# A change to a kernel

A Trainium2 kernel in Tile. Each change is traced through the code before it is run; then its result is given, and at the end why.

## The inputs

From the reference program:

~~~python
kernel_name = 'mk_adj_seq_d1_adj_256_870abe'
def setup_inputs(seed: int = 0):
    np.random.seed(seed)
    _w = jnp.asarray
    def _rec_inputs():
        import jax
        import jax.numpy as jnp
        _gk = jax.random.key(seed)
        x = -9.806e-05 + 1 * jax.random.normal(jax.random.fold_in(_gk, 1), (16, 1024, 256), jnp.float32)
        _a = jax.random.bernoulli(jax.random.fold_in(_gk, 2), 0.00390625, (1024, 1024))
        _a = jnp.logical_or(_a, jnp.swapaxes(_a, -1, -2))
        _a = jnp.logical_or(_a, jnp.eye(1024, dtype=bool))
        _af = _a.astype(jnp.float32)
        _af = _af * jax.random.uniform(jax.random.fold_in(_gk, 3), (1024, 1024), jnp.float32, 0.05, 0.189921)
        adj = _af
        return x, adj
    x, adj = _rec_inputs()
    def _L0_gnn_setup():
        import jax, jax.numpy as jnp
        import numpy as np
        B, C, D = (16, 128, 256)
        key = jax.random.key(seed)
        ks = jax.random.split(key, 12)
        s = 0.05
        return {'h_t': jax.random.normal(ks[0], (B, C, D), jnp.float32), 'A_a': jax.random.normal(ks[1], (C, C), jnp.float32) * s, 'A_m': jax.random.normal(ks[2], (C, C), jnp.float32) * s, 'W1': jax.random.normal(ks[3], (2 * D, D), jnp.float32) * s, 'b1': jax.random.normal(ks[4], (D,), jnp.float32) * s, 'W2': jax.random.normal(ks[5], (D, 1), jnp.float32) * s, 'b2': jax.random.normal(ks[6], (1,), jnp.float32) * s, 'Wa': jax.random.normal(ks[7], (D, D), jnp.float32) * s, 'ba': jax.random.normal(ks[8], (D,), jnp.float32) * s, 'Wm': jax.random.normal(ks[9], (D, D), jnp.float32) * s, 'bm': jax.random.normal(ks[10], (D,), jnp.float32) * s, 'beta1': jnp.float32(1.0), 'beta2': jnp.float32(1.0), 'beta3': jnp.float32(1.0)}
    _L0_gnn_all = _L0_gnn_setup()
    _L0_gnn_in = {k: v for k, v in _L0_gnn_all.items() if k in ('W1', 'b1', 'W2', 'b2', 'Wa', 'ba', 'Wm', 'bm', 'beta1', 'beta2', 'beta3', )}
    del _L0_gnn_all
    return {
        "x": x,
        "adj": adj,
        "L0_gnn_W1": _L0_gnn_in["W1"],
        "L0_gnn_b1": _L0_gnn_in["b1"],
        "L0_gnn_W2": _L0_gnn_in["W2"],
        "L0_gnn_b2": _L0_gnn_in["b2"],
        "L0_gnn_Wa": _L0_gnn_in["Wa"],
        "L0_gnn_ba": _L0_gnn_in["ba"],
        "L0_gnn_Wm": _L0_gnn_in["Wm"],
        "L0_gnn_bm": _L0_gnn_in["bm"],
        "L0_gnn_beta1": _L0_gnn_in["beta1"],
        "L0_gnn_beta2": _L0_gnn_in["beta2"],
        "L0_gnn_beta3": _L0_gnn_in["beta3"],
    }
~~~

## The kernel

This version passes the check below.

~~~python
from contextlib import ExitStack
import concourse.bass as bass
import concourse.tile as tile
from concourse import bass_isa, mybir
from concourse._compat import with_exitstack
from concourse.masks import make_identity
FP = mybir.dt.float32
FR = mybir.dt.float32r
I32 = mybir.dt.int32
AF = mybir.ActivationFunctionType
ALU = mybir.AluOpType
AX = mybir.AxisListType
P = 128
@with_exitstack
def kernel_body(
    ctx: ExitStack,
    tc: tile.TileContext,
    x: bass.AP,
    xT: bass.AP,
    adj: bass.AP,
    adjT: bass.AP,
    W1: bass.AP,
    b1: bass.AP,
    W2: bass.AP,
    b2: bass.AP,
    Wa: bass.AP,
    ba: bass.AP,
    Wm: bass.AP,
    bm: bass.AP,
    beta1: bass.AP,
    beta2: bass.AP,
    beta3: bass.AP,
    out: bass.AP,
):
    nc = tc.nc
    B, N, D = x.shape
    NT = N // P
    DC = D // P
    GB = 4
    NG = B // GB
    GD = GB * D
    W = 64
    NW = P // W
    TW = 5
    E = TW * P
    S = 24
    RC = 5 + S
    BIG = float(N * N)
    assert D == 256 and DC == 2 and NW == 2 and S % 8 == 0
    const = ctx.enter_context(tc.tile_pool(name="const", bufs=1))
    dram = ctx.enter_context(tc.tile_pool(name="dram", bufs=1, space=bass.MemoryType.DRAM))
    table = [dram.tile([N, 2 * GD], FP, name=f"table{g}") for g in range(NG)]
    who = [dram.tile([P, E], FP, name=f"who{w}") for w in range(NT * NW)]
    adj_flat = adjT.rearrange("v (u one) -> (v u) one", one=1)
    x_rows = x.rearrange("b n d -> n b d")
    xT_rows = xT.rearrange("b (c p) n -> p (b c) n", p=P)
    def load_rows(src, n, name):
        t = const.tile([P, n], FP, name=name)
        nc.scalar.dma_start(t, bass.AP(tensor=src.tensor, offset=src.offset, ap=[[0, P], [1, n]]))
        return t
    def load_weights(src, name):
        t = const.tile([P, DC, D], FP, name=name)
        nc.scalar.dma_start(t, src.rearrange("(c p) k -> p c k", p=P))
        return t
    w_u = load_weights(W1[0:D], "w_u")
    w_v = load_weights(W1[D:2 * D], "w_v")
    b1_b = load_rows(b1, D, "b1_b")
    w2_b = load_rows(W2, D, "w2_b")
    b2_b = load_rows(b2, 1, "b2_b")
    def iota(shape, pattern, base, step, name):
        t = const.tile(shape, FP, name=name)
        nc.gpsimd.iota(t, pattern=pattern, base=base, channel_multiplier=step,
                       allow_small_or_imprecise_dtypes=True)
        return t
    ident = const.tile([P, P], FP, name="ident")
    make_identity(nc, ident)
    ones = const.tile([P, 2], FP, name="ones")
    nc.vector.memset(ones[:, 0:1], 1.0)
    nc.vector.memset(ones[:, 1:2], -1.0)
    ukey = const.tile([P, N], FP, name="ukey")
    nc.vector.tensor_tensor_scan(ukey, ones[:, 0:1].to_broadcast([P, N]), ones[:, 1:2].to_broadcast([P, N]),
                                 float(N + 1), ALU.mult, ALU.add)
    slot = iota([P, E], [[1, E]], 0, 0, "slot")
    slot_of = iota([P, TW], [[P, TW]], 0, 1, "slot_of")
    nth = iota([P, S], [[1, S]], 0, 0, "nth")
    place = iota([P, W], [[1, W]], 0, 0, "place")
    row = iota([P, 1], [[0, 1]], 0, 1, "row")
    row_of = iota([P, NW, 2, W], [[W, NW], [0, 2], [1, W]], 0, 0, "row_of")
    mine = const.tile([P, NW, P], FP, name="mine")
    nc.vector.tensor_scalar(mine, row_of.rearrange("p w t v -> p w (t v)"), row, None, ALU.is_equal)
    before = const.tile([P, NW, P], FP, name="before")
    nc.vector.tensor_scalar(before, row_of.rearrange("p w t v -> p w (t v)"), row, None, ALU.is_gt)
    swap = const.tile([P, P], FR, name="swap")
    far = iota([P, NW, W], [[-W, NW], [1, W]], W, 0, "far")
    nc.vector.tensor_scalar(swap, far.rearrange("p w v -> p (w v)"), row, None, ALU.is_equal)
    late = const.tile([P, 1], FP, name="late")
    nc.vector.tensor_scalar(late, row, float(W), None, ALU.is_ge)
    nc.vector.tensor_scalar(before[:, 1, :], before[:, 1, :], late, None, ALU.mult)
    ahead = const.tile([P, NW, W], FP, name="ahead")
    for w in range(NW):
        nc.vector.tensor_copy(ahead[:, w, :], before[:, w, :W])
    uidx = const.tile([P, NT * NW, TW], I32, name="uidx")
    vidx = const.tile([P, NT * NW, TW], I32, name="vidx")
    val = const.tile([P, NT * NW, TW], FP, name="val")
    onehot = const.tile([P, NT * NW, TW, W], mybir.dt.bfloat16, name="onehot")
    thr = const.tile([P, NT], FP, name="thr")
    rest = const.tile([P, NT], FP, name="rest")
    nc.gpsimd.memset(val, 0.0)
    turns = const.tile([P, NT + 1], I32, name="turns")
    main = ctx.enter_context(ExitStack())
    gat = main.enter_context(tc.tile_pool(name="gat", bufs=1))
    one = main.enter_context(tc.tile_pool(name="one", bufs=1))
    big = main.enter_context(tc.tile_pool(name="big", bufs=2))
    pvp = main.enter_context(tc.tile_pool(name="pvp", bufs=NT))
    wk = main.enter_context(tc.tile_pool(name="wk", bufs=3))
    psc = main.enter_context(tc.tile_pool(name="psc", bufs=2, space=bass.MemoryType.PSUM))
    psa = main.enter_context(tc.tile_pool(name="psa", bufs=1, space=bass.MemoryType.PSUM))
    psm = main.enter_context(tc.tile_pool(name="psm", bufs=2, space=bass.MemoryType.PSUM))
    def small(name):
        return psm.tile([P, 512], FP, name="misc")
    def aside(vt):
        return psc.tile([P, GD], FP, name="pc") if vt < EARLY else small("pl")
    def lists(vt):
        key = big.tile([P, N], FP, name="key", bufs=2)
        nc.sync.dma_start(key, adjT[vt * P:(vt + 1) * P, :])
        yield
        R = wk.tile([P, RC], FP, name="R", bufs=2)
        top = R[:, 5:5 + S]
        count = wk.tile([P, 1], FP, name="count", bufs=2)
        unread = one.tile([P, N], mybir.dt.bfloat16, name="unread")
        nc.vector.scalar_tensor_tensor(key, key, 0.0, ukey, ALU.not_equal, ALU.mult)
        nc.scalar.activation(unread, key, AF.Sign, accum_out=count)
        for s in range(0, S, 8):
            yield
            nc.vector.max(top[:, s:s + 8], key)
            if s + 8 < S:
                nc.vector.scalar_tensor_tensor(key, key, top[:, s + 7:s + 8], key, ALU.is_lt, ALU.mult)
        used = wk.tile([P, S], FP, name="used", bufs=2)
        nc.vector.tensor_scalar(used, top, 0.0, None, ALU.is_gt, ALU.add, accum_out=R[:, 0:1])
        nc.vector.memset(R[:, 1:2], 0.0)
        nc.vector.tensor_scalar(R[:, 2:3], row, float(N), float(vt * P * N), ALU.mult, ALU.add)
        nc.vector.memset(R[:, 3:4], 1.0)
        nc.vector.scalar_tensor_tensor(R[:, 4:5], late, -float(W), row, ALU.mult, ALU.add)
        yield
        pw = aside(vt)
        for w in range(NW):
            nc.tensor.matmul(pw[:, w * RC:(w + 1) * RC], mine[:, w, :], R, start=True, stop=True)
        for w in range(NW):
            nc.tensor.matmul(pw[:, NW * RC + w:NW * RC + w + 1], before[:, w, :], R[:, 0:1], start=True, stop=True)
        nc.tensor.matmul(pw[:, NW * RC + NW:NW * RC + NW + 1], ahead.rearrange("p w v -> p (w v)"), R[:, 0:1],
                         start=True, stop=True)
        yield
        Rw = wk.tile([P, NW * RC + NW + 1], FP, name="Rw", bufs=2)
        nc.scalar.copy(Rw, pw[:, :NW * RC + NW + 1])
        held = wk.tile([P, 1], FP, name="held", bufs=2)
        nc.vector.tensor_scalar(held, Rw[:, NW * RC + NW:], -1.0, float(E), ALU.mult, ALU.add)
        nc.vector.tensor_scalar(held, held, 0.0, R[:, 0:1], ALU.max, ALU.min)
        nc.vector.tensor_tensor(rest[:, vt:vt + 1], count, held, ALU.subtract)
        none = wk.tile([P, 1], FP, name="none", bufs=2)
        nc.vector.tensor_scalar(none, held, 0.0, float(N + 1), ALU.is_equal, ALU.mult)
        nc.vector.tensor_scalar(held, held, -1.0, None, ALU.add)
        last = wk.tile([P, 1], FP, name="last", bufs=2)
        nc.vector.scalar_tensor_tensor(used, nth, held, top, ALU.is_equal, ALU.mult, accum_out=last)
        nc.vector.tensor_tensor(thr[:, vt:vt + 1], last, none, ALU.add)
        for w in range(NW):
            i = vt * NW + w
            Rv = Rw[:, w * RC:(w + 1) * RC]
            first = Rw[:, NW * RC + w:NW * RC + w + 1]
            nc.vector.tensor_tensor(Rv[:, 0:1], Rv[:, 0:1], first, ALU.add)
            nc.vector.tensor_copy(Rv[:, 1:2], first)
            early = wk.tile([P, E], FP, name="early", bufs=1)
            nc.vector.tensor_scalar(early, slot, Rv[:, 0:1], None, ALU.is_lt)
            mark = big.tile([P, E], FR, name="made", bufs=1)
            nc.vector.scalar_tensor_tensor(mark, slot, first, early, ALU.is_ge, ALU.mult)
            yield
            nc.sync.dma_start(who[i], mark.bitcast(FP))
            pe = aside(vt)
            for j in range(TW):
                nc.tensor.matmul(pe[:, j * RC:(j + 1) * RC], mark[0:W, j * P:(j + 1) * P].bitcast(FP), Rv[0:W, :],
                                 start=True, stop=True)
            yield
            L = wk.tile([P, TW, RC], FP, name="L", bufs=2)
            nc.scalar.copy(L, pe[:, :TW * RC].rearrange("p (j r) -> p j r", r=RC))
            s_of = wk.tile([P, TW], FP, name="s_of", bufs=2)
            nc.vector.tensor_tensor(s_of, slot_of, L[:, :, 1], ALU.subtract)
            eq = wk.tile([P, TW, S], FP, name="eq", bufs=2)
            nc.vector.tensor_tensor(eq, nth.unsqueeze(1).to_broadcast([P, TW, S]),
                                    s_of.unsqueeze(2).to_broadcast([P, TW, S]), ALU.is_equal)
            nc.vector.tensor_tensor(eq, eq, L[:, :, 5:], ALU.mult)
            k_of = wk.tile([P, TW], FP, name="k_of", bufs=2)
            nc.vector.tensor_reduce(k_of, eq, AX.X, ALU.add)
            nc.vector.tensor_scalar(uidx[:, i, :], k_of, -1.0, float(N), ALU.mult, ALU.add)
            nc.vector.tensor_tensor(k_of, L[:, :, 2], k_of, ALU.subtract)
            nc.vector.scalar_tensor_tensor(k_of, L[:, :, 3], -BIG, k_of, ALU.mult, ALU.add)
            nc.vector.tensor_scalar(vidx[:, i, :], k_of, BIG + N, None, ALU.add)
            nc.vector.tensor_tensor(onehot[:, i], place.unsqueeze(1).to_broadcast([P, TW, W]),
                                    L[:, :, 4:5].to_broadcast([P, TW, W]), ALU.is_equal)
            yield
            for j in range(TW):
                nc.gpsimd.indirect_dma_start(
                    out=val[:, i, j:j + 1], out_offset=None, in_=adj_flat,
                    in_offset=bass.IndirectOffsetOnAxis(ap=vidx[:, i, j:j + 1], axis=0),
                    bounds_check=N * N - 1, oob_is_err=False)
    def count_rest():
        longest = const.tile([P, NT], FP, name="longest")
        nc.gpsimd.partition_all_reduce(longest, rest, P, bass_isa.ReduceOp.max)
        most = const.tile([P, 1], FP, name="most")
        nc.vector.tensor_reduce(most, longest, AX.X, ALU.max)
        nc.vector.tensor_copy(turns[:, :NT], longest)
        nc.vector.tensor_copy(turns[:, NT:], most)
    due = {}
    def after(step, f):
        due.setdefault(step, []).append(f)
    pv, hTs = {}, {}
    def load_hT(k):
        g, nt = divmod(k, NT)
        if g < NG:
            hTs[k] = big.tile([P, GB, DC, P], FP, name="hT")
            nc.sync.dma_start(hTs[k].rearrange("p b c n -> p (b c) n"),
                              xT_rows[:, g * GB * DC:(g + 1) * GB * DC, nt * P:(nt + 1) * P])
    def rows(k):
        g, nt = divmod(k, NT)
        step = yield
        load_hT(k + 1)
        nc.scalar.dma_start(table[g][nt * P:(nt + 1) * P, GD:].rearrange("n (b d) -> n b d", b=GB),
                            x_rows[nt * P:(nt + 1) * P, g * GB:(g + 1) * GB, :])
        hT = hTs.pop(k)
        tab = big.tile([P, GD], FP, name="tab")
        for h in range(2):
            c = slice(2 * h * D, (2 * h + 2) * D)
            for wt in (w_u, w_v):
                p = small("p")
                for bb in range(2):
                    for i in range(DC):
                        nc.tensor.matmul(p[:, bb * D:(bb + 1) * D], hT[:, 2 * h + bb, i, :], wt[:, i, :],
                                         start=(i == 0), stop=(i == DC - 1))
                if wt is w_u:
                    nc.scalar.copy(tab[:, c], p)
                    if h == 1:
                        after(step + 1, lambda: nc.sync.dma_start(table[g][nt * P:(nt + 1) * P, :GD], tab))
                else:
                    def keep(h=h, c=c, p=p):
                        if h == 0:
                            pv[k] = pvp.tile([P, GD], FP, name="pv")
                        nc.vector.tensor_tensor(pv[k][:, c].rearrange("p (b d) -> p b d", b=2),
                                                p.rearrange("p (b d) -> p b d", b=2),
                                                b1_b.unsqueeze(1).to_broadcast([P, 2, D]), ALU.add)
                    after(step + 1, keep)
                if h == 0 or wt is w_u:
                    step = yield
    cuts = {}
    def halves(k):
        top = one.tile([P, GD], FR, name="top")
        nc.scalar.copy(top, pv[k])
        yield
        X = cuts[k] = big.tile([P, NW, GD], FR, name="X")
        low = one.tile([P, GD], FR, name="low")
        nc.vector.tensor_tensor(low, pv[k], top.bitcast(FP), ALU.subtract)
        for w in range(NW):
            s = slice(w * W, (w + 1) * W)
            nc.scalar.copy(X[s, w, :], pv[k][s])
            yield
        for h in range(2):
            c = slice(2 * h * D, (2 * h + 2) * D)
            pl = small("pl")
            nc.tensor.matmul(pl, swap, low[:, c], start=True, stop=True)
            for w in range(NW):
                s = slice((1 - w) * W, (2 - w) * W)
                nc.scalar.copy(X[s, w, c], pl[s])
            yield
        del pv[k]
    NF = 5
    fetched = []
    for i in range(NF):
        t = gat.tile([P, 2 * GD], FP, name=f"fetched{i}")
        nc.gpsimd.memset(t, 0.0)
        fetched.append(t)
    def chain(*gens):
        for gen in gens:
            yield from gen
    EARLY = 4
    engines = mybir.EngineType
    main.enter_context(tc.manual_schedule(
        engines={engines.PE, engines.DVE, engines.Activation, engines.Pool, engines.SP}))
    def do(step):
        for f in due.pop(step, ()):
            f()
    pair = [lists(0), lists(1)]
    next(pair[0])
    load_hT(0)
    next(pair[1])
    all_rows = chain(*[rows(k) for k in range(NG * NT)])
    next(all_rows)
    made = 2
    parts = None
    m = -4 * NT
    while m < 0 or any(pair):
        if m < 0:
            all_rows.send(m - 10)
        if m == 5 - 4 * NT:
            parts = halves(0)
        if parts:
            next(parts, None)
        for i in range(2):
            if pair[i] and not (m < 2 - 4 * NT and i == 1) and next(pair[i], 0) == 0:
                pair[i] = lists(made) if made < EARLY else None
                made += 1
                if pair[i]:
                    next(pair[i])
        do(m - 10)
        m += 1
    do(m - 10)
    w_a = load_weights(Wa, "w_a")
    w_m = load_weights(Wm, "w_m")
    bias = load_rows(bm, D, "bias")
    ba_b = load_rows(ba, D, "ba_b")
    be1 = load_rows(beta1, 1, "be1")
    be2 = load_rows(beta2, 1, "be2")
    be3 = load_rows(beta3, 1, "be3")
    nc.vector.tensor_scalar(ba_b, ba_b, be2, None, ALU.mult)
    nc.vector.scalar_tensor_tensor(bias, bias, be3, ba_b, ALU.mult, ALU.add)
    nc.vector.tensor_scalar(w_a, w_a, be2, None, ALU.mult)
    nc.vector.tensor_scalar(w_m, w_m, be3, None, ALU.mult)
    T = TW * NW
    BS = NG * NT
    def where(n):
        k, s = divmod(n, T)
        g, vt = divmod(k, NT)
        w, j = divmod(s, TW)
        return k, g, vt, w, j
    marks, pcs, accs, hbs, LTs, lefts = {}, {}, {}, {}, {}, {}
    def fetch(n):
        k, g, vt, w, j = where(n)
        nc.gpsimd.indirect_dma_start(
            out=fetched[n % NF], out_offset=None, in_=table[g],
            in_offset=bass.IndirectOffsetOnAxis(ap=uidx[:, vt * NW + w, j:j + 1], axis=0),
            bounds_check=N - 1, oob_is_err=False)
    def load_mark(q):
        marks[q] = big.tile([P, E], FR, name="mark")
        nc.sync.dma_start(marks[q].bitcast(FP), who[q % (NT * NW)])
    def expand(n):
        k, g, vt, w, j = where(n)
        pcs[n] = psc.tile([P, GD], FP, name="pc")
        for h in range(2):
            c = slice(2 * h * D, (2 * h + 2) * D)
            nc.tensor.matmul(pcs[n][:, c], marks[n // TW][:, j * P:(j + 1) * P], cuts[k][:, w, c],
                             start=True, stop=True)
    def left_adj(n):
        k, g, vt, w, j = where(n)
        i = vt * NW + w
        lefts[n] = wk.tile([P, GB, 2, W], FP, name="left")
        nc.scalar.activation(lefts[n][:, :, w, :], onehot[:, i, j, :].unsqueeze(1).to_broadcast([P, GB, W]),
                             AF.Copy, scale=val[:, i, j:j + 1])
    def gate(n):
        k, g, vt, w, j = where(n)
        t = big.tile([P, GB, D], FP, name="t")
        nc.vector.tensor_tensor(t, fetched[n % NF][:, :GD].rearrange("p (b d) -> p b d", b=GB),
                                pcs.pop(n).rearrange("p (b d) -> p b d", b=GB), ALU.add)
        sc = wk.tile([P, GB], FP, name="sc")
        for b in range(GB):
            nc.vector.scalar_tensor_tensor(t[:, b, :], t[:, b, :], 0.0, w2_b,
                                           ALU.max, ALU.mult, accum_out=sc[:, b:b + 1])
        gt = wk.tile([P, GB], FP, name="gt")
        nc.scalar.activation(gt, sc, AF.Sigmoid, bias=b2_b)
        for b in range(GB):
            nc.scalar.activation(lefts[n][:, b, 1 - w, :], lefts[n][:, b, w, :], AF.Copy, scale=gt[:, b:b + 1])
    def aggregate(n):
        k, g, vt, w, j = where(n)
        if j == 0:
            accs[n // TW] = psa.tile([P, GB, D], FP, name="acc")
        left, f = lefts.pop(n), fetched[n % NF]
        for b in range(GB):
            nc.tensor.matmul(accs[n // TW][:, b, :], left[:, b].rearrange("p k v -> p (k v)"),
                             f[:, GD + b * D:GD + (b + 1) * D],
                             start=(j == 0 and b % 2 == 0), stop=(j == TW - 1), skip_group_check=True)
    def window_end(q, step):
        k, w = divmod(q, NW)
        ev = one.tile([P, GB, D], FP, name="ev")
        nc.scalar.copy(ev, accs.pop(q))
        m0, a0 = w * W, (1 - w) * W
        def times_h():
            nc.vector.tensor_tensor(ev[m0:m0 + W], ev[m0:m0 + W], hbs[k][m0:m0 + W], ALU.mult)
        after(step + 1, times_h)
        def turn_over():
            if w == 0:
                LTs[k] = one.tile([P, GB * DC, 2, P], FP, name="LT")
            LT = LTs[k]
            for q in range(2):
                pt = small("pt")
                for i in range(4):
                    b, c = divmod(q * 4 + i, DC)
                    nc.tensor.transpose(pt[:, i * P:(i + 1) * P], ev[:, b, c * P:(c + 1) * P], ident)
                src = pt.rearrange("p (i s) -> p i s", i=4)
                nc.scalar.copy(LT[:, q * 4:q * 4 + 4, 0, w * W:(w + 1) * W], src[:, :, m0:m0 + W])
                nc.scalar.copy(LT[:, q * 4:q * 4 + 4, 1, w * W:(w + 1) * W], src[:, :, a0:a0 + W])
        return turn_over
    def block_end(k, step):
        g, vt = divmod(k, NT)
        hb = hbs[k]
        after(step + 1, lambda: nc.vector.scalar_tensor_tensor(
            hb, hb, be1, bias.unsqueeze(1).to_broadcast([P, GB, D]), ALU.mult, ALU.add))
        for h in range(2):
            pz = small("pz")
            for bb in range(2):
                b = 2 * h + bb
                for i, wt in enumerate((w_m, w_a)):
                    for c in range(DC):
                        nc.tensor.matmul(pz[:, bb * D:(bb + 1) * D], LTs[k][:, b * DC + c, i, :], wt[:, c, :],
                                         start=(i == 0 and c == 0), stop=(i == 1 and c == DC - 1))
                if bb == 0:
                    step = yield
            def add(h=h, pz=pz):
                nc.vector.tensor_tensor(hb[:, 2 * h:2 * h + 2, :], pz.rearrange("p (b d) -> p b d", b=2),
                                        hb[:, 2 * h:2 * h + 2, :], ALU.add)
            after(step + 1, add)
            if h == 1:
                after(step + 2, lambda: nc.sync.dma_start(
                    out[g * GB:(g + 1) * GB, vt * P:(vt + 1) * P, :].rearrange("b p d -> p b d"), hb))
            step = yield
        del hbs[k], LTs[k]
    more = chain(*[lists(vt) for vt in range(EARLY, NT)])
    turn = end = parts = None
    pieces = 4 * NT
    load_mark(0)
    load_mark(1)
    for n in range(2):
        expand(n)
    left_adj(0)
    for n in range(NF):
        fetch(n)
    total = BS * T
    for n in range(total + T):
        k, s = divmod(n, T)
        g, vt = divmod(k, NT)
        if s == 0:
            if k < BS:
                hbs[k] = big.tile([P, GB, D], FP, name="h_blk")
                nc.sync.dma_start(hbs[k], x_rows[vt * P:(vt + 1) * P, g * GB:(g + 1) * GB, :])
            parts = halves(k + 1) if k + 1 < BS else None
        if n % TW == TW - 2 and n + TW < total:
            load_mark(n // TW + 1)
        if 1 <= n <= total:
            aggregate(n - 1)
            if n - 1 + NF < total:
                fetch(n - 1 + NF)
        if n < total:
            gate(n)
            if n + 1 < total:
                left_adj(n + 1)
        do(n)
        if n % TW == 0 and 1 <= n <= total:
            turn = window_end(n // TW - 1, n)
        if n < total:
            next(more, None)
        if s in (2, 8) and turn:
            turn()
            turn = None
        if s == 3 and k > 0:
            end = block_end(k - 1, n)
            next(end)
        elif s in (4, 5, 6) and k > 0:
            end.send(n)
            if s == 6:
                next(end, None)
        if parts and s >= 1:
            next(parts, None)
        if pieces < 4 * min(g + 2, NG) * NT and (s in (0, 1, 7, 9) or s == 8 and vt % 2):
            pieces += 1
            try:
                all_rows.send(n)
            except StopIteration:
                pass
        if n + 2 < total:
            expand(n + 2)
        if n == 60:
            count_rest()
    assert not due and next(more, None) is None
    main.close()
    any_left = nc.values_load(turns[0:1, NT:NT + 1], min_val=0, max_val=N,
                              skip_runtime_bounds_check_because="a count of at most N")
    with tc.If(any_left > 0):
        with ExitStack() as s2:
            fb = s2.enter_context(tc.tile_pool(name="fb", bufs=1))
            fw = s2.enter_context(tc.tile_pool(name="fw", bufs=2))
            fps = s2.enter_context(tc.tile_pool(name="fps", bufs=1, space=bass.MemoryType.PSUM))
            for vt in range(NT):
                hb = fb.tile([P, B, D], FP, name="fb_h")
                nc.sync.dma_start(hb, x_rows[vt * P:(vt + 1) * P, :, :])
                pvb = fb.tile([P, B, D], FP, name="fb_pv")
                for b in range(B):
                    hT = fw.tile([P, DC, P], FP, name="fb_hT")
                    nc.sync.dma_start(hT, xT_rows[:, b * DC:(b + 1) * DC, vt * P:(vt + 1) * P])
                    pp = fps.tile([P, D], FP, name="fb_pp")
                    for c in range(DC):
                        nc.tensor.matmul(pp, hT[:, c, :], w_v[:, c, :], start=(c == 0), stop=(c == DC - 1))
                    nc.vector.tensor_tensor(pvb[:, b, :], pp, b1_b, ALU.add)
                adj_b = fb.tile([P, N], FP, name="fb_adj")
                nc.sync.dma_start(adj_b, adjT[vt * P:(vt + 1) * P, :])
                key = fb.tile([P, N], FP, name="fb_key")
                nc.vector.scalar_tensor_tensor(key, adj_b, 0.0, ukey, ALU.not_equal, ALU.mult)
                nc.vector.scalar_tensor_tensor(key, key, thr[:, vt:vt + 1], key, ALU.is_lt, ALU.mult)
                am = fb.tile([P, 2, B, D], FP, name="fb_am")
                nc.vector.memset(am, 0.0)
                f = fb.tile([P, 2 * GD], FP, name="fb_f")
                nc.vector.memset(f, 0.0)
                n_turns = nc.values_load(turns[0:1, vt:vt + 1], min_val=0, max_val=N,
                                         skip_runtime_bounds_check_because="a count of at most N")
                with tc.For_i(0, n_turns, 1):
                    top = fw.tile([P, 8], FP, name="fb_top")
                    nc.vector.max(top, key)
                    idx = fw.tile([P, 1], I32, name="fb_idx")
                    nc.vector.tensor_scalar(idx, top[:, 0:1], -1.0, float(N), ALU.mult, ALU.add)
                    v1 = fw.tile([P, 1], FP, name="fb_val")
                    pick = fw.tile([P, N], FP, name="fb_pick", bufs=1)
                    nc.vector.scalar_tensor_tensor(pick, ukey, top[:, 0:1], adj_b, ALU.is_equal, ALU.mult,
                                                   accum_out=v1)
                    nc.vector.scalar_tensor_tensor(key, key, top[:, 0:1], key, ALU.is_lt, ALU.mult)
                    for g in range(NG):
                        nc.gpsimd.indirect_dma_start(
                            out=f, out_offset=None, in_=table[g],
                            in_offset=bass.IndirectOffsetOnAxis(ap=idx, axis=0),
                            bounds_check=N - 1, oob_is_err=False)
                        sc = fw.tile([P, GB], FP, name="fb_sc")
                        for b in range(GB):
                            hid = fw.tile([P, D], FP, name="fb_hid")
                            nc.vector.tensor_tensor(hid, f[:, b * D:(b + 1) * D], pvb[:, g * GB + b, :], ALU.add)
                            nc.vector.scalar_tensor_tensor(hid, hid, 0.0, w2_b, ALU.max, ALU.mult,
                                                           accum_out=sc[:, b:b + 1])
                        wt = fw.tile([P, GB], FP, name="fb_wt")
                        nc.scalar.activation(wt, sc, AF.Sigmoid, bias=b2_b)
                        nc.vector.tensor_scalar(wt, wt, v1, None, ALU.mult)
                        for b in range(GB):
                            hu = f[:, GD + b * D:GD + (b + 1) * D]
                            gb = g * GB + b
                            nc.vector.scalar_tensor_tensor(am[:, 0, gb, :], hu, v1, am[:, 0, gb, :],
                                                           ALU.mult, ALU.add)
                            nc.vector.scalar_tensor_tensor(am[:, 1, gb, :], hu, wt[:, b:b + 1], am[:, 1, gb, :],
                                                           ALU.mult, ALU.add)
                nc.vector.tensor_tensor(am[:, 0], am[:, 0], hb, ALU.mult)
                ob = out[:, vt * P:(vt + 1) * P, :].rearrange("b p d -> p b d")
                nc.sync.dma_start(hb, ob)
                for b in range(B):
                    pt = fps.tile([P, 2, DC, P], FP, name="fb_pt")
                    lt = fw.tile([P, 2, DC, P], FP, name="fb_lt")
                    for k in range(2):
                        for c in range(DC):
                            nc.tensor.transpose(pt[:, k, c, :], am[:, k, b, c * P:(c + 1) * P], ident)
                    nc.vector.tensor_copy(lt, pt)
                    pz = fps.tile([P, D], FP, name="fb_pz")
                    for k, w in enumerate((w_m, w_a)):
                        for c in range(DC):
                            nc.tensor.matmul(pz, lt[:, k, c, :], w[:, c, :],
                                             start=(k == 0 and c == 0), stop=(k == 1 and c == DC - 1))
                    nc.vector.tensor_tensor(hb[:, b, :], pz, hb[:, b, :], ALU.add)
                nc.sync.dma_start(ob, hb)
_W = ["W1", "b1", "W2", "b2", "Wa", "ba", "Wm", "bm", "beta1", "beta2", "beta3"]
_OUTS = [((16, 1024, 256), "float32")]
def kernel(**inputs):
    import numpy as _np
    import concourse.bacc as _bacc
    import concourse.tile as _tile
    from concourse import mybir as _mybir
    from concourse.bass_utils import run_bass_kernel_spmd as _run
    nc = _bacc.Bacc("TRN2", target_bir_lowering=False, num_devices=1)
    x, adj = _np.asarray(inputs["x"]), _np.asarray(inputs["adj"])
    laid = {"x": x, "xT": x.transpose(0, 2, 1), "adj": adj, "adjT": adj.T}
    for name in _W:
        a = _np.asarray(inputs["L0_gnn_" + name])
        laid[name] = a if name in ("W1", "Wa", "Wm") else a.reshape(-1)
    arrays, args = {}, []
    for name, a in laid.items():
        a = _np.ascontiguousarray(a)
        arrays[f"in_{name}_dram"] = a
        args.append(nc.dram_tensor(f"in_{name}_dram", a.shape, _mybir.dt.from_np(a.dtype), kind="ExternalInput").ap())
    for i, (shape, dtype) in enumerate(_OUTS):
        dt = _mybir.dt.from_np(_np.dtype(dtype))
        args.append(nc.dram_tensor(f"out_{i}_dram", shape, dt, kind="ExternalOutput").ap())
    with _tile.TileContext(nc) as tc:
        kernel_body(tc, *args)
    r = _run(nc, [arrays], core_ids=[0])
    return r.results[0]["out_0_dram"]
~~~

## The check

Each version is built for the chip and then run in the instruction-level simulator with its race detector on. The run must end, and the outputs must be finite and agree with the reference within bounds. A version can fail by a data race, a semaphore race, a deadlock, NaN or inf, wrong values, a read of memory that it has not written, or a refusal by the build. The simulator fills memory that was never written with NaN and refuses most reads of bytes that still belong to an earlier tile. Tile gives a tile its slot at its first write; tiles of one tag take their slots in the order in which the code first writes them, while other ready work may be reordered; a deadlock over slots is found when the kernel is built. The race detector takes semaphore waits and drains, with what follows from them, as order. Queue order serves between TensorE's matmuls and transposes, except in the row-tile case below; on another engine it does not order a compute instruction's write after an earlier compute instruction's read, whatever the distance. It also counts as data races, when nothing orders them, two engines on one PSUM bank and 32-partition quadrant, reads included; two matmuls from different row tiles of one tiling mode into one bank and quadrant; and two Pool instructions in which different Q7 cores both read or both write the same 16 partitions, the cores being counted from each operand's start partition. A wait on an engine's compute instruction covers its earlier compute instructions. Most reads of SBUF or PSUM bytes last written under another tensor's name are refused, padding included.

## Change 1, to the kernel above

~~~diff
--- before.py
+++ after.py
@@ -3,7 +3,6 @@
 import concourse.tile as tile
 from concourse import bass_isa, mybir
 from concourse._compat import with_exitstack
-from concourse.masks import make_identity
 FP = mybir.dt.float32
 FR = mybir.dt.float32r
 I32 = mybir.dt.int32
@@ -50,7 +49,7 @@
     const = ctx.enter_context(tc.tile_pool(name="const", bufs=1))
     dram = ctx.enter_context(tc.tile_pool(name="dram", bufs=1, space=bass.MemoryType.DRAM))
     table = [dram.tile([N, 2 * GD], FP, name=f"table{g}") for g in range(NG)]
-    who = [dram.tile([P, E], FP, name=f"who{w}") for w in range(NT * NW)]
+    who = [dram.tile([W, E], FP, name=f"who{w}") for w in range(NT * NW)]
     adj_flat = adjT.rearrange("v (u one) -> (v u) one", one=1)
     x_rows = x.rearrange("b n d -> n b d")
     xT_rows = xT.rearrange("b (c p) n -> p (b c) n", p=P)
@@ -67,38 +66,38 @@
     b1_b = load_rows(b1, D, "b1_b")
     w2_b = load_rows(W2, D, "w2_b")
     b2_b = load_rows(b2, 1, "b2_b")
-    def iota(shape, pattern, base, step, name):
-        t = const.tile(shape, FP, name=name)
-        nc.gpsimd.iota(t, pattern=pattern, base=base, channel_multiplier=step,
-                       allow_small_or_imprecise_dtypes=True)
-        return t
-    ident = const.tile([P, P], FP, name="ident")
-    make_identity(nc, ident)
-    ones = const.tile([P, 2], FP, name="ones")
+    def fixed(shape, name, dt=FP):
+        return const.tile(shape, dt, name=name)
+    ones = fixed([P, 2], "ones")
     nc.vector.memset(ones[:, 0:1], 1.0)
     nc.vector.memset(ones[:, 1:2], -1.0)
-    ukey = const.tile([P, N], FP, name="ukey")
+    ukey = fixed([P, N], "ukey")
     nc.vector.tensor_tensor_scan(ukey, ones[:, 0:1].to_broadcast([P, N]), ones[:, 1:2].to_broadcast([P, N]),
                                  float(N + 1), ALU.mult, ALU.add)
-    slot = iota([P, E], [[1, E]], 0, 0, "slot")
-    slot_of = iota([P, TW], [[P, TW]], 0, 1, "slot_of")
-    nth = iota([P, S], [[1, S]], 0, 0, "nth")
-    place = iota([P, W], [[1, W]], 0, 0, "place")
-    row = iota([P, 1], [[0, 1]], 0, 1, "row")
-    row_of = iota([P, NW, 2, W], [[W, NW], [0, 2], [1, W]], 0, 0, "row_of")
-    mine = const.tile([P, NW, P], FP, name="mine")
-    nc.vector.tensor_scalar(mine, row_of.rearrange("p w t v -> p w (t v)"), row, None, ALU.is_equal)
-    before = const.tile([P, NW, P], FP, name="before")
-    nc.vector.tensor_scalar(before, row_of.rearrange("p w t v -> p w (t v)"), row, None, ALU.is_gt)
-    swap = const.tile([P, P], FR, name="swap")
-    far = iota([P, NW, W], [[-W, NW], [1, W]], W, 0, "far")
-    nc.vector.tensor_scalar(swap, far.rearrange("p w v -> p (w v)"), row, None, ALU.is_equal)
-    late = const.tile([P, 1], FP, name="late")
+    upto = fixed([P, E], "upto")
+    nc.vector.tensor_scalar(upto, ukey[:, :E], -1.0, float(N), ALU.mult, ALU.add)
+    rows32 = fixed([P, 32], "rows32")
+    nc.vector.transpose(rows32, upto[:, :32])
+    row = rows32[:, 0:1]
+    for q in range(1, P // 32):
+        sl = slice(32 * q, 32 * q + 32)
+        nc.vector.tensor_scalar(row[sl], row[sl], float(32 * q), None, ALU.add)
+    late = fixed([P, 1], "late")
     nc.vector.tensor_scalar(late, row, float(W), None, ALU.is_ge)
-    nc.vector.tensor_scalar(before[:, 1, :], before[:, 1, :], late, None, ALU.mult)
-    ahead = const.tile([P, NW, W], FP, name="ahead")
+    soon = fixed([P, 1], "soon")
+    nc.vector.tensor_scalar(soon, row, float(W), None, ALU.is_lt)
+    ahead = fixed([P, P], "ahead")
+    nc.vector.tensor_scalar(ahead[:, :W], upto[:, :W], row, None, ALU.is_gt)
+    nc.vector.tensor_scalar(ahead[:, W:], upto[:, W:P], row, late, ALU.is_gt, ALU.mult)
+    slot_of = fixed([P, NW, TW], "slot_of")
     for w in range(NW):
-        nc.vector.tensor_copy(ahead[:, w, :], before[:, w, :W])
+        nc.vector.tensor_scalar(slot_of[:, w, :], upto[:, :TW], float(P), row, ALU.mult, ALU.add)
+    swap = fixed([P, P], "swap", FR)
+    for w in range(NW):
+        nc.vector.tensor_scalar(swap[:, w * W:(w + 1) * W], upto[:, (1 - w) * W:(2 - w) * W], row, None, ALU.is_equal)
+    ident = fixed([P, P], "ident")
+    nc.vector.tensor_scalar(ident, upto[:, :P], row, None, ALU.is_equal)
+    slot, nth, place = upto, upto[:, :S], upto[:, :W]
     uidx = const.tile([P, NT * NW, TW], I32, name="uidx")
     vidx = const.tile([P, NT * NW, TW], I32, name="vidx")
     val = const.tile([P, NT * NW, TW], FP, name="val")
@@ -137,73 +136,69 @@
                 nc.vector.scalar_tensor_tensor(key, key, top[:, s + 7:s + 8], key, ALU.is_lt, ALU.mult)
         used = wk.tile([P, S], FP, name="used", bufs=2)
         nc.vector.tensor_scalar(used, top, 0.0, None, ALU.is_gt, ALU.add, accum_out=R[:, 0:1])
-        nc.vector.memset(R[:, 1:2], 0.0)
         nc.vector.tensor_scalar(R[:, 2:3], row, float(N), float(vt * P * N), ALU.mult, ALU.add)
         nc.vector.memset(R[:, 3:4], 1.0)
         nc.vector.scalar_tensor_tensor(R[:, 4:5], late, -float(W), row, ALU.mult, ALU.add)
         yield
         pw = aside(vt)
-        for w in range(NW):
-            nc.tensor.matmul(pw[:, w * RC:(w + 1) * RC], mine[:, w, :], R, start=True, stop=True)
-        for w in range(NW):
-            nc.tensor.matmul(pw[:, NW * RC + w:NW * RC + w + 1], before[:, w, :], R[:, 0:1], start=True, stop=True)
-        nc.tensor.matmul(pw[:, NW * RC + NW:NW * RC + NW + 1], ahead.rearrange("p w v -> p (w v)"), R[:, 0:1],
-                         start=True, stop=True)
-        yield
-        Rw = wk.tile([P, NW * RC + NW + 1], FP, name="Rw", bufs=2)
-        nc.scalar.copy(Rw, pw[:, :NW * RC + NW + 1])
+        nc.tensor.matmul(pw[:, 0:1], ahead, R[:, 0:1], start=True, stop=True)
+        yield
+        first = R[:, 1:2]
+        nc.vector.tensor_copy(first, pw[:, 0:1])
         held = wk.tile([P, 1], FP, name="held", bufs=2)
-        nc.vector.tensor_scalar(held, Rw[:, NW * RC + NW:], -1.0, float(E), ALU.mult, ALU.add)
+        nc.vector.tensor_scalar(held, first, -1.0, float(E), ALU.mult, ALU.add)
         nc.vector.tensor_scalar(held, held, 0.0, R[:, 0:1], ALU.max, ALU.min)
+        nc.vector.tensor_tensor(R[:, 0:1], R[:, 0:1], first, ALU.add)
         nc.vector.tensor_tensor(rest[:, vt:vt + 1], count, held, ALU.subtract)
+        early = wk.tile([P, E], FP, name="early", bufs=1)
+        nc.vector.tensor_scalar(early, slot, R[:, 0:1], None, ALU.is_lt)
         none = wk.tile([P, 1], FP, name="none", bufs=2)
         nc.vector.tensor_scalar(none, held, 0.0, float(N + 1), ALU.is_equal, ALU.mult)
         nc.vector.tensor_scalar(held, held, -1.0, None, ALU.add)
+        mark = big.tile([P, E], FP, name="made", bufs=2)
+        nc.vector.scalar_tensor_tensor(mark, slot, first, early, ALU.is_ge, ALU.mult)
         last = wk.tile([P, 1], FP, name="last", bufs=2)
         nc.vector.scalar_tensor_tensor(used, nth, held, top, ALU.is_equal, ALU.mult, accum_out=last)
         nc.vector.tensor_tensor(thr[:, vt:vt + 1], last, none, ALU.add)
-        for w in range(NW):
-            i = vt * NW + w
-            Rv = Rw[:, w * RC:(w + 1) * RC]
-            first = Rw[:, NW * RC + w:NW * RC + w + 1]
-            nc.vector.tensor_tensor(Rv[:, 0:1], Rv[:, 0:1], first, ALU.add)
-            nc.vector.tensor_copy(Rv[:, 1:2], first)
-            early = wk.tile([P, E], FP, name="early", bufs=1)
-            nc.vector.tensor_scalar(early, slot, Rv[:, 0:1], None, ALU.is_lt)
-            mark = big.tile([P, E], FR, name="made", bufs=1)
-            nc.vector.scalar_tensor_tensor(mark, slot, first, early, ALU.is_ge, ALU.mult)
-            yield
-            nc.sync.dma_start(who[i], mark.bitcast(FP))
-            pe = aside(vt)
-            for j in range(TW):
-                nc.tensor.matmul(pe[:, j * RC:(j + 1) * RC], mark[0:W, j * P:(j + 1) * P].bitcast(FP), Rv[0:W, :],
-                                 start=True, stop=True)
-            yield
-            L = wk.tile([P, TW, RC], FP, name="L", bufs=2)
-            nc.scalar.copy(L, pe[:, :TW * RC].rearrange("p (j r) -> p j r", r=RC))
-            s_of = wk.tile([P, TW], FP, name="s_of", bufs=2)
-            nc.vector.tensor_tensor(s_of, slot_of, L[:, :, 1], ALU.subtract)
-            eq = wk.tile([P, TW, S], FP, name="eq", bufs=2)
-            nc.vector.tensor_tensor(eq, nth.unsqueeze(1).to_broadcast([P, TW, S]),
-                                    s_of.unsqueeze(2).to_broadcast([P, TW, S]), ALU.is_equal)
-            nc.vector.tensor_tensor(eq, eq, L[:, :, 5:], ALU.mult)
-            k_of = wk.tile([P, TW], FP, name="k_of", bufs=2)
-            nc.vector.tensor_reduce(k_of, eq, AX.X, ALU.add)
-            nc.vector.tensor_scalar(uidx[:, i, :], k_of, -1.0, float(N), ALU.mult, ALU.add)
-            nc.vector.tensor_tensor(k_of, L[:, :, 2], k_of, ALU.subtract)
-            nc.vector.scalar_tensor_tensor(k_of, L[:, :, 3], -BIG, k_of, ALU.mult, ALU.add)
-            nc.vector.tensor_scalar(vidx[:, i, :], k_of, BIG + N, None, ALU.add)
-            nc.vector.tensor_tensor(onehot[:, i], place.unsqueeze(1).to_broadcast([P, TW, W]),
-                                    L[:, :, 4:5].to_broadcast([P, TW, W]), ALU.is_equal)
-            yield
+        yield
+        RR = wk.tile([P, NW, RC], FP, name="RR", bufs=2)
+        for w, mine in enumerate((soon, late)):
+            nc.vector.tensor_scalar(RR[:, w, :], R, mine, None, ALU.mult)
+            nc.sync.dma_start(who[vt * NW + w], mark[w * W:(w + 1) * W])
+        pe = aside(vt)
+        for j in range(TW):
+            nc.tensor.matmul(pe[:, j * NW * RC:(j + 1) * NW * RC], mark[:, j * P:(j + 1) * P],
+                             RR.rearrange("p w r -> p (w r)"), start=True, stop=True)
+        yield
+        M = NW * TW
+        L = wk.tile([P, M, RC], FP, name="L", bufs=2)
+        nc.scalar.copy(L.rearrange("p (w j) r -> p w j r", w=NW),
+                       pe[:, :M * RC].rearrange("p (j w r) -> p w j r", w=NW, r=RC))
+        s_of = wk.tile([P, M], FP, name="s_of", bufs=2)
+        nc.vector.tensor_tensor(s_of, slot_of.rearrange("p w j -> p (w j)"), L[:, :, 1], ALU.subtract)
+        eq = wk.tile([P, M, S], FP, name="eq", bufs=1)
+        nc.vector.tensor_tensor(eq, nth.unsqueeze(1).to_broadcast([P, M, S]),
+                                s_of.unsqueeze(2).to_broadcast([P, M, S]), ALU.is_equal)
+        nc.vector.tensor_tensor(eq, eq, L[:, :, 5:], ALU.mult)
+        k_of = wk.tile([P, M], FP, name="k_of", bufs=2)
+        nc.vector.tensor_reduce(k_of, eq, AX.X, ALU.add)
+        sl = slice(vt * NW, (vt + 1) * NW)
+        nc.vector.tensor_scalar(uidx[:, sl].rearrange("p w j -> p (w j)"), k_of, -1.0, float(N), ALU.mult, ALU.add)
+        nc.vector.tensor_tensor(k_of, L[:, :, 2], k_of, ALU.subtract)
+        nc.vector.scalar_tensor_tensor(k_of, L[:, :, 3], -BIG, k_of, ALU.mult, ALU.add)
+        nc.vector.tensor_scalar(vidx[:, sl].rearrange("p w j -> p (w j)"), k_of, BIG + N, None, ALU.add)
+        yield
+        nc.vector.tensor_tensor(onehot[:, sl].rearrange("p w j v -> p (w j) v"),
+                                place.unsqueeze(1).to_broadcast([P, M, W]),
+                                L[:, :, 4:5].to_broadcast([P, M, W]), ALU.is_equal)
+        for i in range(vt * NW, (vt + 1) * NW):
             for j in range(TW):
                 nc.gpsimd.indirect_dma_start(
                     out=val[:, i, j:j + 1], out_offset=None, in_=adj_flat,
                     in_offset=bass.IndirectOffsetOnAxis(ap=vidx[:, i, j:j + 1], axis=0),
                     bounds_check=N * N - 1, oob_is_err=False)
+    longest = const.tile([P, NT], FP, name="longest")
     def count_rest():
-        longest = const.tile([P, NT], FP, name="longest")
-        nc.gpsimd.partition_all_reduce(longest, rest, P, bass_isa.ReduceOp.max)
         most = const.tile([P, 1], FP, name="most")
         nc.vector.tensor_reduce(most, longest, AX.X, ALU.max)
         nc.vector.tensor_copy(turns[:, :NT], longest)
@@ -226,10 +221,19 @@
                             x_rows[nt * P:(nt + 1) * P, g * GB:(g + 1) * GB, :])
         hT = hTs.pop(k)
         tab = big.tile([P, GD], FP, name="tab")
-        for h in range(2):
-            c = slice(2 * h * D, (2 * h + 2) * D)
-            for wt in (w_u, w_v):
-                p = small("p")
+        def keep(c, p):
+            if c.start == 0:
+                pv[k] = pvp.tile([P, GD], FP, name="pv")
+            m = (c.stop - c.start) // D
+            nc.vector.tensor_tensor(pv[k][:, c].rearrange("p (b d) -> p b d", b=m),
+                                    p.rearrange("p (b d) -> p b d", b=m),
+                                    b1_b.unsqueeze(1).to_broadcast([P, m, D]), ALU.add)
+        for wt in (w_u, w_v):
+            for h in range(2):
+                c = slice(2 * h * D, (2 * h + 2) * D)
+                if wt is w_v and g == 0 and h == 0:
+                    both = psa.tile([P, GD], FP, name="acc")
+                p = both[:, c] if wt is w_v and g == 0 else small("p")
                 for bb in range(2):
                     for i in range(DC):
                         nc.tensor.matmul(p[:, bb * D:(bb + 1) * D], hT[:, 2 * h + bb, i, :], wt[:, i, :],
@@ -238,14 +242,10 @@
                     nc.scalar.copy(tab[:, c], p)
                     if h == 1:
                         after(step + 1, lambda: nc.sync.dma_start(table[g][nt * P:(nt + 1) * P, :GD], tab))
-                else:
-                    def keep(h=h, c=c, p=p):
-                        if h == 0:
-                            pv[k] = pvp.tile([P, GD], FP, name="pv")
-                        nc.vector.tensor_tensor(pv[k][:, c].rearrange("p (b d) -> p b d", b=2),
-                                                p.rearrange("p (b d) -> p b d", b=2),
-                                                b1_b.unsqueeze(1).to_broadcast([P, 2, D]), ALU.add)
-                    after(step + 1, keep)
+                elif g:
+                    after(step + 1, lambda c=c, p=p: keep(c, p))
+                elif h == 1:
+                    after(step + 1, lambda both=both: keep(slice(0, GD), both))
                 if h == 0 or wt is w_u:
                     step = yield
     cuts = {}
@@ -291,36 +291,42 @@
     next(pair[1])
     all_rows = chain(*[rows(k) for k in range(NG * NT)])
     next(all_rows)
-    made = 2
+    made, at = 2, 0
     parts = None
-    m = -4 * NT
-    while m < 0 or any(pair):
-        if m < 0:
-            all_rows.send(m - 10)
-        if m == 5 - 4 * NT:
+    OP = 4 * NT
+    for m in range(OP):
+        all_rows.send(m - OP - 10)
+        if m == 5:
             parts = halves(0)
         if parts:
             next(parts, None)
-        for i in range(2):
-            if pair[i] and not (m < 2 - 4 * NT and i == 1) and next(pair[i], 0) == 0:
+        for _ in range((m + 1) * 9 * EARLY // OP - m * 9 * EARLY // OP):
+            i = at % 2 if pair[at % 2] else (at + 1) % 2
+            at += 1
+            if pair[i] and next(pair[i], 0) == 0:
                 pair[i] = lists(made) if made < EARLY else None
                 made += 1
                 if pair[i]:
                     next(pair[i])
-        do(m - 10)
-        m += 1
-    do(m - 10)
-    w_a = load_weights(Wa, "w_a")
-    w_m = load_weights(Wm, "w_m")
-    bias = load_rows(bm, D, "bias")
-    ba_b = load_rows(ba, D, "ba_b")
-    be1 = load_rows(beta1, 1, "be1")
-    be2 = load_rows(beta2, 1, "be2")
-    be3 = load_rows(beta3, 1, "be3")
-    nc.vector.tensor_scalar(ba_b, ba_b, be2, None, ALU.mult)
-    nc.vector.scalar_tensor_tensor(bias, bias, be3, ba_b, ALU.mult, ALU.add)
-    nc.vector.tensor_scalar(w_a, w_a, be2, None, ALU.mult)
-    nc.vector.tensor_scalar(w_m, w_m, be3, None, ALU.mult)
+        do(m - OP - 10)
+        if m == OP - 8:
+            w_a = load_weights(Wa, "w_a")
+            w_m = load_weights(Wm, "w_m")
+            bias = load_rows(bm, D, "bias")
+            ba_b = load_rows(ba, D, "ba_b")
+            be1 = load_rows(beta1, 1, "be1")
+            be2 = load_rows(beta2, 1, "be2")
+            be3 = load_rows(beta3, 1, "be3")
+    for i in range(2):
+        for _ in pair[i] or ():
+            pass
+    do(-10)
+    def scale_late():
+        nc.vector.tensor_scalar(ba_b, ba_b, be2, None, ALU.mult)
+        nc.vector.scalar_tensor_tensor(bias, bias, be3, ba_b, ALU.mult, ALU.add)
+        nc.vector.tensor_scalar(w_a, w_a, be2, None, ALU.mult)
+        nc.vector.tensor_scalar(w_m, w_m, be3, None, ALU.mult)
+    after(3, scale_late)
     T = TW * NW
     BS = NG * NT
     def where(n):
@@ -337,7 +343,9 @@
             bounds_check=N - 1, oob_is_err=False)
     def load_mark(q):
         marks[q] = big.tile([P, E], FR, name="mark")
-        nc.sync.dma_start(marks[q].bitcast(FP), who[q % (NT * NW)])
+        src = who[q % (NT * NW)]
+        for h in range(2):
+            nc.scalar.dma_start(marks[q][h * W:(h + 1) * W].bitcast(FP), src)
     def expand(n):
         k, g, vt, w, j = where(n)
         pcs[n] = psc.tile([P, GD], FP, name="pc")
@@ -437,8 +445,6 @@
                 hbs[k] = big.tile([P, GB, D], FP, name="h_blk")
                 nc.sync.dma_start(hbs[k], x_rows[vt * P:(vt + 1) * P, g * GB:(g + 1) * GB, :])
             parts = halves(k + 1) if k + 1 < BS else None
-        if n % TW == TW - 2 and n + TW < total:
-            load_mark(n // TW + 1)
         if 1 <= n <= total:
             aggregate(n - 1)
             if n - 1 + NF < total:
@@ -447,10 +453,12 @@
             gate(n)
             if n + 1 < total:
                 left_adj(n + 1)
+        if n % TW == TW - 1 and n // TW + 2 < total // TW:
+            load_mark(n // TW + 2)
         do(n)
         if n % TW == 0 and 1 <= n <= total:
             turn = window_end(n // TW - 1, n)
-        if n < total:
+        if 0 < n < total and s != 8:
             next(more, None)
         if s in (2, 8) and turn:
             turn()
@@ -473,7 +481,8 @@
         if n + 2 < total:
             expand(n + 2)
         if n == 60:
-            count_rest()
+            nc.gpsimd.partition_all_reduce(longest, rest, P, bass_isa.ReduceOp.max)
+            after(n + 12, count_rest)
     assert not due and next(more, None) is None
     main.close()
     any_left = nc.values_load(turns[0:1, NT:NT + 1], min_val=0, max_val=N,
~~~

### Trace

1. The hunks, in order.
- `make_identity` and the GpSimd iotas are removed. The constants come from `upto`, `rows32` and `row` on VectorE.
- `who` shrinks to [64, 640].
- `lists` gets one prefix matmul into `pw[:, 0:1]`, `mark` as FP with bufs=2, a new `RR`, five matmuls of 58 columns into `pe`, and both windows handled together.
- `longest` is hoisted out of `count_rest`.
- `rows` loops weights outside halves. For g=0 it uses a PSUM tile `both` of tag "acc".
- The prologue is paced by a quota, with the late weight loads at m=24 and `scale_late` at step 3.
- `load_mark` becomes two half DMAs on ScalarE and moves within the loop.
- `next(more)` runs only for n>0 and s≠8.
- The all-reduce stays at n=60 and `count_rest` moves to step 72.

2. Constants. The scan starts at 1025 and adds −1, so ukey[u]=1024−u and upto[u]=u.
- The Trainium skill (VectorE: DVE Perf Modes) states that this transpose works on 32×32 blocks. So `rows32[p,0]`=p mod 32, and adding 32q at partitions 32, 64 and 96 gives row=p.
- `ident`: c==p. `swap[p,v]`: 64+v==p, and `swap[p,64+v]`: v==p, the same as the old `far`.
- `slot_of` = 128j+p for both windows.
- Every operand of each of these instructions starts on the same partition.

3. Does `ahead` keep the old prefix sum? The old `before` compared `row_of` as input with `row` as scalar under `is_gt`. That gives 1 where column > partition, so out[c] sums the counts of p<c.
- New columns 0..63: c>p, which confines p to window 0.
- New columns 64..127: c>p times `late`, so 64≤p<c.
- This equals the old `ahead`. `R[:, 1:2]`, whose memset is gone, is written by `tensor_copy(first, pw[:, 0:1])` before `held`, `mark` and `RR` read it.

4. The new list matmul.
- `held` takes `R[:, 0:1]` before `first` is added to it, and `early` takes it after. Both get the intended value.
- The contraction now runs over 128 partitions, and `RR[:, w]` zeroes the other window's rows. All RC=29 columns of R are written and finite by then.
- The output spans 5×58=290 columns, inside bank 0 of a `pc` or `misc` tile. All five matmuls use the full array, so no row tiles are involved.
- `pe` is laid out (j w r) and is copied into L's (w j) order, which matches `slot_of` and `uidx[:, sl]`.
- Empty slots give L=0, so uidx=1024 and vidx=BIG+1024, both out of bounds. `val` stays 0.

5. `who` and `load_mark`. The old mark held the same 64 rows twice. The new code writes `mark[w*64:(w+1)*64]` and loads it into both halves, so `expand` still sums top and low parts. The dtype is FP on both sides of the DMA.
- Prologue: marks 0 and 1. n=4 loads q=2, first needed by `expand(10)` at n=8.
- With bufs=2, q+2 takes the slot of q. The last reader of q is `expand(5q+4)` at n=5q+2, which is traced before 5q+4.
- The last load is q=63 at n=309, since 61+2<64.

6. Generator counts. `lists` has 9 yields: load, three in the max loop, then five more.
- Each list therefore costs 9 `next` calls after priming, and the quota sums to 36=9×4.
- With alternation, pair[0] finishes lists(0) at at=16 and lists(2) at at=34. pair[1] finishes lists(3) at at=35.
- In `more`, call 1 primes lists(4), and each later list takes 9 calls. Calls fall at n=1..7, 9, then nine per ten steps.
- lists(4): `rest` at call 7 (n=7), `who` at call 8 (n=9), tail at call 10 (n=11).
- lists(7) is primed at call 28. It writes `rest` at call 34 and its tail at call 37, near n=41.
- Block 4 first needs its lists at `load_mark(8)`, n=34. Block 7 needs them at `load_mark(14)`, n=64. The all-reduce at n=60 sees all eight columns of `rest`.

7. Does the `misc` tag (2 slots) deadlock under the manual order? A tile needs the readers of the tile two allocations back traced before its first write.
- In the new `rows`, g>0 allocates u0, u1, v0, v1. The u tiles are read at once, and the v tiles at step+1.
- Block 0 sends at s=0, 1, 7, 9. lists(4) allocates `pw` at n=6, `pe` at n=9, with reads at n=7 and n=10.
- n=6: `pw`, then `pl` of halves(1). With parts stepped from s=1, its yields are s=1 top, s=2 and s=3 copies, s=4 and s=5 the two `pl`, so `pl` falls at n=4 and 5, not at 6.
- n=7: `pw` read; v0 allocated, read at `do(8)`.
- n=8: two `pt`. The second reuses v0's slot, and `do(8)` precedes `turn()`.
- n=9: `pe`, then v1. n=10: `do(10)` reads v1, `more` reads `pe`, and then u0 of rows(9) is allocated.
- Block 1 (vt odd): n=12 two `pt`; n=13 `pz`, whose add is at 15. n=14: `pl` takes the other slot.
- n=15: `do(15)` frees the first `pz`. lists(5) was primed at call 10 (n=11), so calls 11..14 fall at n=12..15, `pw` at call 15 (n=16), read at n=17. The second `pz` at n=15 reuses the first's slot, `pl` follows.
- n=16: `do(16)` comes before `more`. The second `pz` was allocated at s=5 and its second half is written at s=6, with `after(step + 1, add)` landing at 17.

8. Following n=16. The allocation order is pz0 (13), pl (14), pz1 (15), pl (15), pw (16).
- `pw` is allocated in `next(more, None)`, which is traced before `end.send(n)` at s=6.
- Both slots: pz1 is live until `add` at `do(17)`. The `pl` of n=15 was fully read by its ScalarE copies at n=15.
- Slots come from the free pool at first write, so `pw` takes the `pl` slot. The two-back rule of step 7 was stricter than needed. No cycle forms here.
- n=17: pz1 and `pw` are both read before the send allocates. Block 1 sends at s=0, 1, 7, 8, 9, giving u0 (10), u1 (11), v0 (17), v1 (18).
- n=18: `do(18)` frees v0, the two `pt` follow, then v1.
- n=19: `do(19)` frees v1. `pe` (call 17) and u0 of rows(10) take the two slots.
- n=20: `pe` is read, then u1.
- Block 2: v0 at 27; v1 at 29 beside `pe`. The list phase repeats every ten steps, and at most two tiles are live.

9. `both`, with psa bufs=1. Each matmul group stays in one bank, and the group for bb=0 finishes before bb=1 starts. `keep` runs at step+1, two sends before the next `both` is written. rows(7) is kept at `do(-10)`, before the first `acc`. pv[0] is made in `do` at m=4 and `halves(0)` starts at m=5. The PSUM total is unchanged: 4+2+2 banks.

10. pv slots (8).
- rows(8) keeps at n=8, after halves(0) and halves(1) released theirs.
- rows(9)'s v0 keep is at n=18.
- The tables follow the same piece count, and the `tab` store now falls one piece earlier.

11. Late items.
- `scale_late` at step 3 precedes the first `block_end` at n=13.
- `count_rest` fires at `do(72)`.
- SBUF: `made` adds 2560 B, against removed `mine`, `before`, `row_of` and `far` of about 3.5 KiB. `L` grows by 1160 B. The net change is small.

12. Weighing. No certain fault was found. The riskiest new access is the `pw` matmul at n=16, while pz1 holds one `misc` slot. The ScalarE copies `X[s, w, c], pl[s]` at n=15 free the other. The remaining risks are a slot deadlock and a builder refusal of a new operand form. The forecast is a pass.

Verdict before the run: it passes the check (chance of passing: 66 in 100).

### Result

The version passed the check. It also gave the right result on a Trainium2 chip.

## Why change 1 passed

A near version failed with a data race:

~~~text
PsumBankConflict: PSUM bank conflict (core 0): PE WRITE(pc_329) and the earlier PE WRITE(pc_329) both use PSUM bank 0, partitions 0-31, and nothing orders them: the earlier instruction is PE instruction #57 and engine PE is only synchronized with PE instructions through #38. PSUM collision: two Tensor Engine matmuls from different row tiles (stationary operands at SBUF partitions 0 and 64, tiling mode 64x128) write the same PSUM bank quadrant (partitions 0-127 and 0-127) without ordering. The PE array runs different row tiles of one tiling mode concurrently; on trn2 this is NRT error 1004 (PSUM_COLLISION) at 4 or more fp32 columns per matmul and silently wrong sums at 1-2 columns.
[cut]
~~~

From that version to this one (the hunks that bear on the fault; one other is left out):

~~~diff
--- before.py
+++ after.py
@@ -85,4 +85,6 @@
     late = fixed([P, 1], "late")
     nc.vector.tensor_scalar(late, row, float(W), None, ALU.is_ge)
+    soon = fixed([P, 1], "soon")
+    nc.vector.tensor_scalar(soon, row, float(W), None, ALU.is_lt)
     ahead = fixed([P, P], "ahead")
     nc.vector.tensor_scalar(ahead[:, :W], upto[:, :W], row, None, ALU.is_gt)
@@ -160,16 +162,17 @@
         nc.vector.tensor_tensor(thr[:, vt:vt + 1], last, none, ALU.add)
         yield
+        RR = wk.tile([P, NW, RC], FP, name="RR", bufs=2)
+        for w, mine in enumerate((soon, late)):
+            nc.vector.tensor_scalar(RR[:, w, :], R, mine, None, ALU.mult)
+            nc.sync.dma_start(who[vt * NW + w], mark[w * W:(w + 1) * W])
         pe = aside(vt)
-        for w in range(NW):
-            sl = slice(w * W, (w + 1) * W)
-            nc.sync.dma_start(who[vt * NW + w], mark[sl])
-            for j in range(TW):
-                n = w * TW + j
-                nc.tensor.matmul(pe[:, n * RC:(n + 1) * RC], mark[sl, j * P:(j + 1) * P], R[sl, :],
-                                 start=True, stop=True)
+        for j in range(TW):
+            nc.tensor.matmul(pe[:, j * NW * RC:(j + 1) * NW * RC], mark[:, j * P:(j + 1) * P],
+                             RR.rearrange("p w r -> p (w r)"), start=True, stop=True)
         yield
         M = NW * TW
         L = wk.tile([P, M, RC], FP, name="L", bufs=2)
-        nc.scalar.copy(L, pe[:, :M * RC].rearrange("p (j r) -> p j r", r=RC))
+        nc.scalar.copy(L.rearrange("p (w j) r -> p w j r", w=NW),
+                       pe[:, :M * RC].rearrange("p (j w r) -> p w j r", w=NW, r=RC))
         s_of = wk.tile([P, M], FP, name="s_of", bufs=2)
         nc.vector.tensor_tensor(s_of, slot_of.rearrange("p w j -> p (w j)"), L[:, :, 1], ALU.subtract)
~~~

The likeliest place to break was the merged list matmul in `lists`, where both 64-row windows write one PSUM tile `pe`. All 290 columns lie in the first bank of that tile.

The near version contracted each window separately, with `mark[sl, j * P:(j + 1) * P], R[sl, :]`. Its stationary operands start at partitions 0 and 64, the two row tiles the message names. `pc_329` is `pe` from `aside(vt)` with `vt < EARLY`; in the printed code no other `pc` tile is written by 64-row matmuls.

The rule comes from the message and from the Trainium skill (PSUM — Partial Sum Buffer), which agree. Matmuls from different row tiles of one tiling mode must not write one bank and quadrant unordered, and queue order does not order them. At 29 columns per matmul, the message gives error 1004 on trn2; no chip run of that version is shown.

This version uses `mark[:, j * P:(j + 1) * P]` over all 128 partitions, so there is one row tile and TensorE queue order suffices. `tensor_scalar(RR[:, w, :], R, mine, None, ALU.mult)` with `soon` and `late` zeroes the other window's rows. The copy through `"p (j w r) -> p w j r"` restores the window-major order of `L`.

The original kernel was safe because every such matmul used `mark[0:W, ...]`, a single row tile.

The trace in hindsight. Step 4 decided it: "All five matmuls use the full array, so no row tiles are involved." Step 12 ranked the `pw` slot at n=16 above this access.

Step 8 is false at "Block 2: v0 at 27; v1 at 29 beside `pe`". After u0 of `rows(10)` at n=19 and u1 at n=20, v0 falls at n=21 and v1 at n=27; n=29 holds u0 of `rows(11)`. Two live `misc` tiles still suffice in that block.

Step 7 is false in its rule that a tile waits for the tile two allocations back, and in first placing a `pl` at n=6; the trace withdraws both itself. Step 8 rested on builder behaviour that the code does not print, namely `pw` taking the freed slot. The result settles both open doubts: the build found no slot deadlock and refused no operand form.

To carry over. When a change merges matmuls over partition halves into one PSUM tile, check each stationary operand's start partition. Different row tiles of one tiling mode writing one bank and quadrant collide unless they are ordered, while a full 128-partition contraction with a masked operand avoids the conflict.
